# Masked multi-head attention, layer norm, routed expert mixing, batch norm over graphs

A Trainium2 kernel in raw Bass, and a series of changes to it. Each change is traced through the code, then its result is given.

The kernel walks sixteen graphs through sixteen slots of four attention steps each; while graph b attends, the `-` tasks of `TASKS` finish graph b−1 (projection, layer norm, routing, expert, mixing) and the `+` tasks start the Q and K of graph b+1. The tensor engine fills two `p_bank` banks in turn, and the scalar and vector engines empty them, those of Q, K, `X-` and `S-` as high and low parts for later products. The pool engine folds rows of `att` into partial sums, and the sync queue issues the loads, the stores and the Q/K stacking. Most hand-overs are semaphore counts that grow per graph, computed by `wait` as `per * b + more`. A final phase normalises the kept rows over all graphs and reuses `att`, `stage`, `adj_t`, `x1` and `v` as load buffers.

## The inputs

The reference program's inputs, by name, type and shape:

~~~text
x: float32 [16, 512, 512]
adj: float32 [16, 512, 512]
L0_gnn_Wq: float32 [512, 512]
L0_gnn_Wk: float32 [512, 512]
L0_gnn_Wv: float32 [512, 512]
L0_gnn_Wo: float32 [512, 512]
L1_gnn_router_w: float32 [512, 4]
L1_gnn_router_b: float32 [4]
L1_gnn_expert_w: float32 [4, 512, 512]
L1_gnn_bn_gamma: float32 [4, 512]
L1_gnn_bn_beta: float32 [4, 512]
~~~

## The kernel

This version passes the check below. Parts that the changes do not touch are left out, as marked.

~~~python
from contextlib import ExitStack
import concourse.bass as bass
from concourse import mybir
P = 128
F32 = mybir.dt.float32
F32R = mybir.dt.float32r
I32 = mybir.dt.int32
ALU = mybir.AluOpType
ACT = mybir.ActivationFunctionType
AX = mybir.AxisListType
EPS = 1e-5
HEADS = 16
HG = 4
LEAD = 8
EXP_LEAD = 6
TASKS = {
    0: [("V", 0), ("V", 1)],
    1: [("V", 2), ("V", 3), ("O-", 0)],
    2: [("Q", 2), ("K", 2), ("O-", 1)],
    3: [("O-", 2), ("O-", 3)],
    4: [("Q", 3)],
    5: [("sum-", 0), ("K", 3)],
    6: [("route-", 0)],
    7: [("X-", 0), ("X-", 1)],
    8: [("S-", 0), ("X-", 2), ("S-", 1)],
    9: [("X-", 3), ("S-", 2)],
    10: [("Q+", 0), ("S-", 3)],
    11: [("M-", 0), ("K+", 0)],
    12: [("M-", 1)],
    13: [("M-", 2)],
    14: [("M-", 3), ("Q+", 1)],
    15: [("K+", 1)],
}
AHEAD = [("Q+", 0), ("K+", 0), ("Q+", 1), ("K+", 1)]
SPLIT_SLOTS = {1: 0, 3: 1, 5: 2, 7: 3, 9: 4}
def build_gnn_layers(nc, x, xT, adj, adjT, wqT, wkT, wvT, woT, router_w, router_b, experts, gammaT, betaT, out):
    B, N, D = x.shape
    NT = N // P
    DT = D // P
    E = experts.shape[0]
    HD = D // HEADS
    GROUPS = HEADS // HG
    UNITS = GROUPS * NT
    STEPS = UNITS * HG
    PAIRS = UNITS // 2
    HALF_SCALE = 0.5 * float(D) ** -0.5
    assert (N, D, E, HD, HG * HD) == (512, 512, 4, 32, P)
    def by_tile(w):
        return w.rearrange("(t p) n -> p t n", p=P)
    ctx = ExitStack()
    with ctx:
        def sb(name, shape, dt=F32):
            return ctx.enter_context(nc.sbuf_tensor(name, shape, dt))
        def pb(name):
            return ctx.enter_context(nc.psum_tensor(name, [P, 512], F32))
        def sem(name):
            return ctx.enter_context(nc.semaphore(name))
        qk_dram = nc.dram_tensor("qk_split", (2, GROUPS, P, 2, DT, P), F32, kind="Internal").ap()
        vo_dram = nc.dram_tensor("vo_split", (2, P, 2, DT, D), F32, kind="Internal").ap()
        ex_dram = nc.dram_tensor("expert_split", (E, P, 2, DT, D), F32, kind="Internal").ap()
        x1_dram = nc.dram_tensor("x1_kept", (B, NT, P, D), F32, kind="Internal").ap()
        mixed_dram = nc.dram_tensor("mixed_kept", (B, DT, P, N), F32, kind="Internal").ap()
# ... lines 63 to 68 left out
        v = sb("v", [P, NT, D])
        xt = sb("xt", [P, 2, DT, N], F32R)
        stage = sb("stage", [P, 4, 512])
        adj_t = sb("adj_t", [P, NT, N])
        x1 = sb("x1", [P, NT, D])
        ot = sb("ot", [P, 2, GROUPS, N], F32R)
        att = sb("att", [P, 4, HG, N])
        pt = sb("pt", [P, HG, NT, 2 * P])
        x1t = sb("x1t", [P, 2, 2, DT, P], F32R)
        sup = sb("sup", [P, 2, NT, D], F32R)
        fold1 = sb("fold1", [P, 256])
        fold2 = sb("fold2", [P, 2, HG, P // 2])
        gam = fold1[:, 0:DT * E].rearrange("p (t e) -> p t e", t=DT)
        bet = fold1[:, DT * E:2 * DT * E].rearrange("p (t e) -> p t e", t=DT)
        bn_raw = sb("bn_raw", [P, B, DT, 6])
        ident = sb("ident", [P, P])
        small = sb("small", [P, 64])
        ones, eps_c = small[:, 0:1], small[:, 1:2]
        rb, iota4 = small[:, 4:8], small[:, 8:12]
# ... lines 88 to 105 left out
        act_v = sem("act_v"); act_mixed = sem("act_mixed"); act_std = sem("act_std")
        act_xt = sem("act_xt"); act_at = sem("act_at")
        dve_logit = sem("dve_logit"); dve_stat = sem("dve_stat"); dve_norm = sem("dve_norm")
        dve_lo = {k: sem("dve_lo_" + k) for k in "QKXS"}
        dve_ot = sem("dve_ot"); dve_y = sem("dve_y"); dve_ln = sem("dve_ln"); dve_pick = sem("dve_pick")
        dve_choice = sem("dve_choice"); dve_applied = sem("dve_applied"); dve_chain = sem("dve_chain")
        dve_x1 = sem("dve_x1"); dve_mean = sem("dve_mean"); dve_route = sem("dve_route")
        dve_bn = sem("dve_bn"); dve_xt = sem("dve_xt"); dve_split = sem("dve_split")
        pool_fold1 = sem("pool_fold1"); pool_halved = sem("pool_halved"); pool_fold2 = sem("pool_fold2"); pool_at = sem("pool_at")
        pool_const = sem("pool_const")
        ld_const = sem("ld_const"); ld_raw = sem("ld_raw"); st_split = sem("st_split")
        ld_qw = sem("ld_qw"); ld_kw = sem("ld_kw"); ld_wv = sem("ld_wv"); ld_wo = sem("ld_wo"); ld_ex = sem("ld_ex")
        ld_xt = sem("ld_xt"); ld_at = sem("ld_at"); ld_x = sem("ld_x")
        ld_adj = [sem(f"ld_adj{t}") for t in range(NT)]
        q_stacked = [sem(f"q_stacked{i}") for i in range(2)]
        k_stacked = [sem(f"k_stacked{i}") for i in range(2)]
        st_x1 = sem("st_x1"); st_mixed = sem("st_mixed")
        dve_bnorm = sem("dve_bnorm"); act_bnorm = sem("act_bnorm")
# ... lines 124 to 129 left out
        def wait(eng, s, b, per, more):
            if isinstance(b, int):
                if per * b + more > 0:
                    eng.wait_ge(s, per * b + more)
            else:
                assert per * 2 + more > 0
                eng.wait_ge(s, b * per + more)
                if eng.engine == mybir.EngineType.SP:
                    settle(eng)
        def settle(eng):
            eng.sem_inc(passed_sp if eng.engine == mybir.EngineType.SP else passed_dve, 1)
        def dram(ap, b, off):
            if isinstance(b, int):
                return ap[b + off]
            rest = " ".join(f"d{i}" for i in range(2, len(ap.shape)))
            return ap[bass.ds(b + off, 1)].rearrange(f"a d1 {rest} -> (a d1) {rest}")
        def present(name, has_prev, has_next, attends):
            if name.endswith("-"):
                return has_prev
            if name.endswith("+"):
                return has_next
            return attends
        def slot_tasks(u, kind):
            return [t for t in TASKS.get(u, []) if present(t[0], *kind)]
        EMPTIED = {2 * (pair + 1): pair for pair in range(-1, PAIRS - 1) if pair != 0}
        EMPTIED[3] = 0
        bank_of = {}
        for k, t in enumerate(t for u in range(UNITS) for t in TASKS[u]):
            bank_of[t] = k % 2
        assert sum(map(len, TASKS.values())) % 2 == 0
        def done_by(b, task):
            name, i = task
# ... lines 162 to 174 left out
        def bank_user_before(task, kind, kind_before):
            at = order.index(task)
            for t in reversed(order[:at]):
                if bank_of[t] == bank_of[task] and present(t[0], *kind):
                    return t, 0
            if kind_before is not None:
                for t in reversed(order):
                    if bank_of[t] == bank_of[task] and present(t[0], *kind_before):
                        return t, 1
            return [t for t in AHEAD if bank_of[t] == bank_of[task]][-1], 1
        def wait_bank(eng, b, task, kind, kind_before):
            t, back = bank_user_before(task, kind, kind_before)
            s, per, more = done_by(b, t)
            wait(eng, s, b, per, more - per * back)
        def plan(u, kind):
            tasks = slot_tasks(u, kind)
            total = 4 * len(tasks)
            steps = []
            for j in range(HG):
                lo, hi = total * j // HG, total * (j + 1) // HG
                steps.append([(tasks[c // 4], c % 4) for c in range(lo, hi)])
            return steps
        def three_pass(eng, bank, lhs, rhs, kt, last):
            eng.matmul(bank, lhs(0), rhs(0), start=(kt == 0), stop=False)
            eng.matmul(bank, lhs(0), rhs(1), start=False, stop=False)
            return eng.matmul(bank, lhs(1), rhs(0), start=False, stop=last)
        def pe_chunk(eng, b, task, c, kind, kind_before):
# ... lines 202 to 220 left out
            elif name == "O-":
                if c == 0 and i == 0:
                    wait(eng, ld_wo, b, 16, 0)
                    wait(eng, dve_ot, b, PAIRS, 0)
                mm = three_pass(eng, bank[:, :], lambda h: ot[:, h, c, i * P:(i + 1) * P],
                                lambda h: slot_b[:, h, c, :], c, c == DT - 1)
# ... lines 227 to 237 left out
            elif name == "X-":
                mm = eng.transpose(bank[:, c * P:(c + 1) * P], x1[:, i, c * P:(c + 1) * P], ident[:, :])
            elif name == "S-":
                if c == 0:
                    wait(eng, dve_lo["X"], b, NT, i + 1 - NT)
                    if i == 0:
                        wait(eng, ld_ex, b, 16, 0)
                mm = three_pass(eng, bank[:, :], lambda h: x1t[:, i % 2, h, c, :], lambda h: slot_a[:, h, c, :],
                                c, c == DT - 1)
            else:
                if c == 0 and i == 0:
                    wait(eng, dve_lo["S"], b, NT, 0)
                    wait(eng, pool_at, b, NT, 0)
                mm = three_pass(eng, bank[:, :], lambda h: sup[:, h, c, i * P:(i + 1) * P],
                                lambda h: slot_b[:, h, c, :], c, c == NT - 1)
            if c == 3:
                mm.then_inc(pe[name.rstrip("+-")], 1)
        def wait_stacked(eng, which, b, g):
            wait(eng, (q_stacked, k_stacked)[which][g % 2], b, GROUPS // 2 * 256, (g // 2 + 1) * 256)
        def pe_scores(eng, b, r):
            u, j = divmod(r, HG)
            g, t = divmod(u, NT)
            if j == 0 and t == 0:
                wait_stacked(eng, 0, b, g)
                wait_stacked(eng, 1, b, g)
            wait(eng, dve_logit, b, STEPS, r - 1)
            eng.matmul(s_bank[r % 2][:, :], q_stack[:, g % 2, j, t * P:(t + 1) * P], k_stack[:, g % 2, j, :],
                       start=True, stop=True).then_inc(pe["score"], 1)
        def pe_turn(eng, b, r):
            u, j = divmod(r, HG)
            wait(eng, dve_norm, b, STEPS, r + 1)
            wait(eng, act_pt, b, STEPS, r - 1)
            for m in range(NT):
                mm = eng.transpose(t_bank[r % 2][:, m * P:(m + 1) * P],
                                   att[:, u % 4, j, m * P:(m + 1) * P], ident[:, :])
            mm.then_inc(pe["turn"], 1)
        def pe_pv(eng, b, u):
            pair, g = u // 2, u // NT
            wait(eng, act_pt, b, STEPS, 4 * u + 4)
            wait(eng, dve_ot, b, PAIRS, pair - 1)
            wait(eng, act_v, b, NT, NT)
            for m in range(NT):
                for j in range(HG):
                    head = g * HG + j
                    mm = eng.matmul(o_bank[pair % 2][j * HD:(j + 1) * HD, 0:2 * P],
                                    v[:, m, head * HD:(head + 1) * HD], pt[:, j, m, :],
                                    start=(m == 0), stop=(m == NT - 1), tile_position=(0, j * HD))
            mm.then_inc(pe["pv"], 1)
        def pe_slot(eng, b, u, kind, kind_before):
            attends, has_next = kind[2], kind[1]
# ... lines 288 to 298 left out
        def act_task(eng, b, task, kind):
            name, i = task
            bank = p_bank[bank_of[task]]
            if name[0] in "QK":
# ... lines 303 to 306 left out
                eng.activation(qk_t[:, which, 0, :], bank[:, :], ACT.Copy,
                               scale=HALF_SCALE if which == 0 else 1.0).then_inc(act_hi[name[0]], 1)
            elif name == "V":
                wait(eng, pe["V"], b, NT, i + 1)
                if i == 0:
                    wait(eng, pe["pv"], b, PAIRS, 0)
                eng.activation(v[:, i, :], bank[:, :], ACT.Copy).then_inc(act_v, 1)
            elif name == "X-":
                wait(eng, pe["X"], b, NT, i + 1 - NT)
                wait(eng, pe["S"], b, NT, i - 1 - NT)
                eng.activation(x1t[:, i % 2, 0, :, :].rearrange("p t n -> p (t n)"), bank[:, :],
                               ACT.Copy).then_inc(act_hi["X"], 1)
            elif name == "S-":
                wait(eng, pe["S"], b, NT, i + 1 - NT)
                if i == 0:
                    wait(eng, pe["M"], b, DT, -DT)
                    if isinstance(b, int) and b == 1:
                        eng.wait_ge(st_split, 16 * SPLIT_STORES)
                eng.activation(sup[:, 0, i, :], bank[:, :], ACT.Copy).then_inc(act_hi["S"], 1)
            elif name == "M-":
                wait(eng, pe["M"], b, DT, i + 1 - DT)
                if i == 0:
                    wait(eng, pe["X"], b, NT, 0)
                    wait(eng, st_x1, b, 16, 0)
                eng.activation(x1[:, i, :], bank[:, :], ACT.Copy).then_inc(act_mixed, 1)
        def act_exp_step(eng, b, r):
            u, j = divmod(r, HG)
            wait(eng, dve_logit, b, STEPS, r + 1)
            wait(eng, pool_fold1, b, STEPS, r + 1)
            eng.activation(att[:, u % 4, j, :], att[:, u % 4, j, :], ACT.Exp, bias=nmax[:, u % 4, j:j + 1],
                           scale=-1.0, accum_out=rsum[:, u % 4, j:j + 1]).then_inc(act_exp, 1)
        def act_ot_hi(eng, b, pair):
            g, half = divmod(pair % PAIRS, 2)
            wait(eng, pe["pv"], b, PAIRS, pair + 1)
            if pair == 0:
                wait(eng, pe["O"], b, NT, 2 - NT)
            elif pair == 1:
                wait(eng, pe["O"], b, NT, 0)
            eng.activation(ot[:, 0, g, half * 256:half * 256 + 256], o_bank[pair % 2][:, 0:256],
                           ACT.Copy).then_inc(act_ot, 1)
        def act_slot(eng, b, u, kind, kind_before):
            has_prev, has_next, attends = kind
# ... lines 349 to 352 left out
            if u == 4 and has_prev:
                wait(eng, pe["O"], b, NT, 0)
                wait(eng, ld_at, b, 16, 0)
                eng.activation(slot_b[:, 0, :, :], stage[:, :, :], ACT.Copy).then_inc(act_at, 1)
            if u == 9 and has_next:
                wait(eng, pe["K"], b, GROUPS, GROUPS)
                wait(eng, pe["Q"], b, GROUPS, GROUPS)
                wait(eng, ld_xt, b, 16, 32)
                eng.activation(xt[:, 0, :, :], stage[:, :, :], ACT.Copy).then_inc(act_xt, 1)
            if u in EMPTIED and (attends if u else has_prev):
                act_ot_hi(eng, b, EMPTIED[u])
            for j in range(HG):
                r = HG * u + j
                if attends and r >= 0:
                    wait(eng, pe["turn"], b, STEPS, r + 1)
                    if u % 2 == 0 and j == 0:
                        wait(eng, pe["pv"], b, PAIRS, u // 2)
                    eng.activation(pt[:, j, :, (u % 2) * P:(u % 2 + 1) * P],
                                   t_bank[r % 2][:, :].rearrange("p (m n) -> p m n", m=NT),
                                   ACT.Copy).then_inc(act_pt, 1)
                e = r + EXP_LEAD
                if e >= 0 and ((attends and e < STEPS) or (has_next and e >= STEPS)):
# ... lines 375 to 378 left out
        def dve_logits(eng, b, r):
            u, j = divmod(r, HG)
            t = u % NT
            wait(eng, pe["score"], b, STEPS, r + 1)
            if j == 0:
                if u % UNITS < NT:
                    wait(eng, ld_adj[t], b, 16, 16 * (1 + u // UNITS))
                wait(eng, pe["turn"], b, STEPS, 4 * (u - 4) + 4)
            if not isinstance(b, int):
                settle(eng)
# ... lines 389 to 391 left out
        def dve_stats(eng, b, u):
            wait(eng, pool_fold2, b, STEPS, HG * (u + 1))
            wait(eng, dve_norm, b, STEPS, HG * u)
            eng.tensor_reduce(total[:, :], fold2[:, u % 2, :, :], AX.X, ALU.add).then_inc(dve_stat, 1)
            wait(eng, act_exp, b, STEPS, HG * (u + 1))
            wait(eng, dve_stat, b, 4 * UNITS, 4 * u + 1)
            eng.scalar_tensor_tensor(out=live[:, :], in0=total[:, :], scalar=0.0, in1=nmax[:, u % 4, :],
                                     op0=ALU.not_equal, op1=ALU.logical_or).then_inc(dve_stat, 1)
            eng.reciprocal(rinv[:, :], rsum[:, u % 4, :]).then_inc(dve_stat, 1)
            wait(eng, dve_stat, b, 4 * UNITS, 4 * u + 3)
            eng.tensor_tensor(rinv[:, :], rinv[:, :], live[:, :], ALU.mult).then_inc(dve_stat, 1)
            wait(eng, dve_stat, b, 4 * UNITS, 4 * u + 4)
        def dve_normalise(eng, b, r):
            u, j = divmod(r, HG)
            eng.tensor_scalar(att[:, u % 4, j, :], att[:, u % 4, j, :], rinv[:, j:j + 1], None,
                              ALU.mult).then_inc(dve_norm, 1)
        def dve_low(eng, dst, src, hi, scale=1.0):
            if scale == 1.0:
                return eng.tensor_tensor(dst, src, hi.bitcast(F32), ALU.subtract)
            return eng.scalar_tensor_tensor(out=dst, in0=src, scalar=scale, in1=hi.bitcast(F32), op0=ALU.mult,
                                            op1=ALU.subtract)
        def dve_task(eng, b, task, kind):
            name, i = task
            bank = p_bank[bank_of[task]]
            if name[0] in "QK":
# ... lines 417 to 419 left out
                dve_low(eng, qk_t[:, which, 1, :], bank[:, :], qk_t[:, which, 0, :],
                        HALF_SCALE if which == 0 else 1.0).then_inc(dve_lo[name[0]], 1)
            elif name == "O-":
                wait(eng, pe["O"], b, NT, i + 1 - NT)
                wait(eng, ld_x, b, 16, 0)
                eng.tensor_tensor(x1[:, i, :], bank[:, :], x1[:, i, :], ALU.add).then_inc(dve_y, 1)
                wait(eng, dve_y, b, NT, i + 1 - NT)
                eng.bn_stats(ln_raw[:, i, :], x1[:, i, :]).then_inc(dve_ln, 1)
                wait(eng, dve_ln, b, 8, 2 * i + 1 - 8)
                settle(eng)
                eng.bn_aggr(ln_mv[:, i, :], ln_raw[:, i, :]).then_inc(dve_ln, 1)
            elif name == "sum-":
                wait(eng, pe["sum"], b, 1, 0)
                eng.tensor_scalar(xmean[:, :], bank[:, 0:DT], 1.0 / N, None, ALU.mult).then_inc(dve_mean, 1)
            elif name == "route-":
                wait(eng, pe["route"], b, 1, 0)
                eng.tensor_tensor(rt[:, 0, :], bank[:, 0:E], rb[:, :], ALU.add).then_inc(dve_route, 1)
                wait(eng, dve_route, b, 4, -3)
                eng.tensor_reduce(rt[:, 1, 0:1], rt[:, 0, :], AX.X, ALU.max).then_inc(dve_route, 1)
# ... lines 439 to 441 left out
                wait(eng, dve_route, b, 4, -1)
                eng.tensor_tensor(rt[:, 3, :], rt[:, 2, :], iota4[:, :], ALU.add).then_inc(dve_route, 1)
            elif name in ("X-", "S-"):
                k = name[0]
                wait(eng, act_hi[k], b, NT, i + 1 - NT)
                if k == "X":
                    dve_low(eng, x1t[:, i % 2, 1, :, :].rearrange("p t n -> p (t n)"), bank[:, :],
                            x1t[:, i % 2, 0, :, :].rearrange("p t n -> p (t n)")).then_inc(dve_lo["X"], 1)
                else:
                    dve_low(eng, sup[:, 1, i, :], bank[:, :], sup[:, 0, i, :]).then_inc(dve_lo["S"], 1)
            elif name == "M-":
                wait(eng, act_mixed, b, DT, i + 1 - DT)
                row = slice(b - 1, b) if isinstance(b, int) else bass.ds(b - 1, 1)
                eng.bn_stats(bn_raw[:, row, i, :].rearrange("p o s -> p (o s)"), x1[:, i, :]).then_inc(dve_bn, 1)
        def dve_choose(eng, b):
            wait(eng, dve_route, b, 4, 0)
            eng.tensor_reduce(rt[:, 1, 1:2], rt[:, 3, :], AX.X, ALU.min).then_inc(dve_pick, 1)
            wait(eng, dve_pick, b, 3, -2)
            eng.tensor_scalar(pick[:, :], rt[:, 1, 1:2], float(E), float(E - 1), ALU.add,
                              ALU.min).then_inc(dve_pick, 1)
            eng.tensor_scalar(rt[:, 2, :], iota4[:, :], float(E), None, ALU.subtract).then_inc(dve_pick, 1)
            wait(eng, dve_pick, b, 3, 0)
            row = slice(b - 1, b) if isinstance(b, int) else bass.ds(b - 1, 1)
            eng.tensor_scalar(chosen[:, row, :], rt[:, 2:3, :], rt[:, 1, 1:2], None,
                              ALU.is_equal).then_inc(dve_choice, 1)
        def dve_slot(eng, b, u, kind, kind_before):
            has_prev, has_next, attends = kind
            work = plan(u, kind) if u >= 0 else [[]] * HG
            if u == 9 and has_next:
                wait(eng, act_xt, b, 1, 2)
                dve_low(eng, xt[:, 1, :, :], stage[:, :, :], xt[:, 0, :, :]).then_inc(dve_xt, 1)
            if u in EMPTIED and (attends if u else has_prev):
                pair = EMPTIED[u]
                g, half = divmod(pair % PAIRS, 2)
                wait(eng, act_ot, b, PAIRS, pair + 1)
                dve_low(eng, ot[:, 1, g, half * 256:half * 256 + 256], o_bank[pair % 2][:, 0:256],
                        ot[:, 0, g, half * 256:half * 256 + 256]).then_inc(dve_ot, 1)
            for j in range(HG):
                r = HG * u + j
# ... lines 481 to 501 left out
        def pool_slot(eng, b, u, kind, kind_before):
            has_prev, has_next, attends = kind
            for j in range(HG):
                r = HG * u + j + LEAD
                if (attends and r < STEPS) or (has_next and r >= STEPS):
                    uu, jj = divmod(r, HG)
                    wait(eng, dve_logit, b, STEPS, r + 1)
                    wait(eng, pool_fold2, b, STEPS, r)
                    a = att[:, uu % 4, jj, :]
                    eng.tensor_tensor(fold1[:, :], a[:, 0:256], a[:, 256:512], ALU.add).then_inc(pool_fold1, 1)
                    wait(eng, pool_fold1, b, STEPS, r + 1)
                    eng.tensor_tensor(fold1[:, 0:P], fold1[:, 0:P], fold1[:, P:2 * P],
                                      ALU.add).then_inc(pool_halved, 1)
                    wait(eng, pool_halved, b, STEPS, r + 1)
                    if jj == 0:
                        wait(eng, dve_stat, b, 4 * UNITS, 4 * (uu - 2) + 1)
                    eng.tensor_tensor(fold2[:, uu % 2, jj, :], fold1[:, 0:P // 2], fold1[:, P // 2:P],
                                      ALU.add).then_inc(pool_fold2, 1)
            if has_prev and 4 <= u < 4 + NT:
                t = u - 4
                if t == 0:
                    wait(eng, act_at, b, 1, 0)
                eng.tensor_tensor(slot_b[:, 1, t, :], stage[:, t, :], slot_b[:, 0, t, :].bitcast(F32),
                                  ALU.subtract).then_inc(pool_at, 1)
        def stack(eng, b, which, g):
            src_sem_hi, src_sem_lo = act_hi["QK"[which]], dve_lo["QK"[which]]
            wait(eng, src_sem_hi, b, GROUPS, g + 1)
            wait(eng, src_sem_lo, b, GROUPS, g + 1)
            wait(eng, pe["score"], b, STEPS, NT * HG * (g - 1))
            dst = (q_stack, k_stack)[which][:, g % 2]
            done = (q_stacked, k_stacked)[which][g % 2]
            for block in range(4):
                part = block // 2 if which == 0 else block % 2
                for j in range(HG):
                    eng.dma_start(dst[block * HD:(block + 1) * HD, j, :].bitcast(F32),
                                  qk_t[j * HD:(j + 1) * HD, which, part, :].bitcast(F32)).then_inc(done, 16)
        def load_qk_w(eng, b, which, g):
            wait(eng, pe["QK"[which]], b, GROUPS, g)
            eng.dma_start(qk_w[:, which].bitcast(F32), qk_dram[which, g % GROUPS]).then_inc((ld_qw, ld_kw)[which], 16)
        def sp_slot(eng, b, u, kind, kind_before):
            has_prev, has_next, attends = kind
            if u == 0:
                if attends:
                    stack(eng, b, 1, 1)
                if has_prev:
                    wait(eng, act_xt, b, 1, 1 if attends else 0)
                    wait(eng, dve_xt, b, 1, 1 if attends else 0)
                    eng.dma_start(stage[:, :, :], dram(adjT, b, -1).rearrange("(t p) n -> p t n", p=P))\
                        .then_inc(ld_at, 16)
# ... lines 551 to 560 left out
                if u == 7:
                    stack(eng, b, 1, 3)
            if has_next:
                if u == 7:
                    load_qk_w(eng, b, 0, 4)
                    load_qk_w(eng, b, 1, 4)
                if u == 10:
                    stack(eng, b, 0, 4)
                    load_qk_w(eng, b, 0, 5)
                if u == 11:
                    stack(eng, b, 1, 4)
                    load_qk_w(eng, b, 1, 5)
                if u == 14:
                    stack(eng, b, 0, 5)
                    load_qk_w(eng, b, 0, 6)
            if has_prev:
                if u == 5:
                    wait(eng, dve_x1, b, NT, 0)
                    eng.dma_start(dram(x1_dram, b, -1).rearrange("t p n -> p t n"), x1[:, :, :]).then_inc(st_x1, 16)
                if u == 6:
                    wait(eng, dve_pick, b, 3, -1)
# ... lines 582 to 588 left out
            if u == 8 and has_next:
                wait(eng, pool_at, b, NT, 0)
                wait(eng, act_at, b, 1, 0)
                wait(eng, act_xt, b, 1, 1)
                wait(eng, dve_xt, b, 1, 1)
                eng.dma_start(stage[:, :, :], dram(xT, b, 1).rearrange("(t p) n -> p t n", p=P)).then_inc(ld_xt, 16)
            if 11 <= u <= 14 and has_next:
                t = u - 11
                wait(eng, dve_logit, b, STEPS, HG * (3 * NT + t + 1))
                eng.dma_start(adj_t[:, t, :], dram(adj, b, 1)[t * P:(t + 1) * P, :]).then_inc(ld_adj[t], 16)
            if u == 12 and has_next:
                wait(eng, pe["S"], b, NT, 0)
                if not has_prev:
                    wait(eng, pe["V"], b, NT, NT)
                eng.dma_start(slot_a[:].bitcast(F32), vo_dram[0]).then_inc(ld_wv, 16)
            if has_prev and u >= 12:
                i = u - 12
                wait(eng, act_mixed, b, DT, i + 1 - DT)
                eng.dma_start(dram(mixed_dram, b, -1)[i], x1[:, i, :]).then_inc(st_mixed, 16)
            if u == 15 and attends:
                wait(eng, pe["M"], b, DT, 0)
                if not has_prev:
                    eng.wait_ge(st_split, 16 * SPLIT_STORES)
                eng.dma_start(slot_b[:].bitcast(F32), vo_dram[1]).then_inc(ld_wo, 16)
                wait(eng, st_mixed, b, 16 * DT, 0)
                wait(eng, dve_bn, b, DT, 0)
                eng.dma_start(x1[:, :, :], dram(x, b, 0).rearrange("(t p) n -> p t n", p=P)).then_inc(ld_x, 16)
        raw_buf = [att[:, 0], att[:, 1]]
        hilo_buf = [att[:, 2:4], pt[:, :].rearrange("p a b c -> p (a b c)").rearrange("p (h t n) -> p h t n", h=2, t=4)]
        early = [by_tile(wqT), by_tile(wkT), by_tile(wvT)]
        late = [by_tile(woT)] + [by_tile(experts[e]) for e in range(E)]
        sup_w = sup[:].bitcast(F32)
        SPLIT_STORES = 4 + 4 + 1 + 1 + E
        def dve_split_weights(eng, raw, hilo, n):
            eng.tensor_copy(hilo[:, 0].bitcast(F32R), raw).then_inc(dve_split, 1)
            eng.wait_ge(dve_split, 2 * n + 1)
            eng.tensor_tensor(hilo[:, 1].bitcast(F32R), raw, hilo[:, 0], ALU.subtract).then_inc(dve_split, 1)
        FIRST, MID, LAST, TAIL = (False, True, True), (True, True, True), (True, False, True), (True, False, False)
# ... lines 627 to 639 left out
                slot(eng, B - 1, u, LAST, MID)
            for u in range(UNITS):
                slot(eng, B, u, TAIL, LAST)
        y_buf = [att[:, i] for i in range(4)]
        z_buf = [stage, adj_t, x1, v]
        back_bank = [p_bank[0], p_bank[1], t_bank[0], t_bank[1], s_bank[0], s_bank[1], o_bank[0], o_bank[1]]
        bn_all = fold2[:, :].rearrange("p a b c -> p (a b c)")
        bn_s = bn_all[:, 0:2 * B * DT].rearrange("p (s b t) -> p s b t", s=2, b=B)
        tmp = bn_all[:, P:4 * P]
        bn_tmp = tmp[:, 0:B * DT].rearrange("p (b t) -> p b t", b=B)
        bn_sum = tmp[:, 64:64 + 2 * E * DT].rearrange("p (s e t) -> p s e t", s=2, e=E)
        bn_cnt = tmp[:, 96:96 + E]
        bn_scale = tmp[:, 128:128 + E * DT].rearrange("p (e t) -> p e t", e=E)
        bn_shift = tmp[:, 144:144 + E * DT].rearrange("p (e t) -> p e t", e=E)
        bn_w1 = tmp[:, 160:160 + E * DT].rearrange("p (e t) -> p e t", e=E)
        g_scale = tmp[:, 192:192 + B * DT].rearrange("p (b t) -> p b t", b=B)
        g_shift = tmp[:, 256:256 + B * DT].rearrange("p (b t) -> p b t", b=B)
# ... lines 657 to 659 left out
        def _(sp):
# ... lines 661 to 677 left out
            load_qk_w(sp, 0, 1, 0)
            sp.dma_start(slot_a[:].bitcast(F32), vo_dram[0]).then_inc(ld_wv, 16)
            for t in range(NT):
                sp.dma_start(adj_t[:, t, :], adj[0, t * P:(t + 1) * P, :]).then_inc(ld_adj[t], 16)
# ... lines 682 to 687 left out
            def late_weights(u):
                if u in SPLIT_SLOTS:
                    n = SPLIT_SLOTS[u]
                    if n == 0:
                        sp.dma_start(x1[:, :, :], late[0]).then_inc(ld_raw, 16)
                    sp.wait_ge(dve_split, 6 + 2 * (n + 1))
                    sp.dma_start(vo_dram[1] if n == 0 else ex_dram[n - 1], sup_w).then_inc(st_split, 16)
                    if n + 1 < len(late):
                        sp.dma_start(x1[:, :, :], late[n + 1]).then_inc(ld_raw, 16)
            graphs(sp, sp_slot, in_first=late_weights)
            sp.wait_ge(pool_fold2, B * STEPS)
            sp.dma_start(gam[:, :, :], gammaT.rearrange("(t p) e -> p t e", p=P)).then_inc(ld_const, 16)
            sp.dma_start(bet[:, :, :], betaT.rearrange("(t p) e -> p t e", p=P)).then_inc(ld_const, 16)
            sp.wait_ge(st_x1, 16 * B)
            sp.wait_ge(st_mixed, 16 * DT * B)
            sp.wait_ge(act_mixed, DT * B)
            sp.wait_ge(dve_bn, DT * B)
            for i in range(4):
                sp.dma_start(y_buf[i], mixed_dram[i].rearrange("t p n -> p t n")).then_inc(f_loadm[i], 16)
                sp.dma_start(z_buf[i][:, :, :], x1_dram[i].rearrange("t p n -> p t n")).then_inc(f_loadx[i], 16)
            def mixed_next(k, i):
                wait(sp, pe_back, k, 4 * NT, NT * (i + 1))
                sp.dma_start(y_buf[i], dram(mixed_dram, 4 * k, i + 4).rearrange("t p n -> p t n"))\
                    .then_inc(f_loadm[i], 16)
            def store(k, i):
                wait(sp, dve_out, k, 4 * NT, NT * (i + 1))
                sp.dma_start(dram(out, 4 * k, i).rearrange("(t p) n -> p t n", p=P), z_buf[i][:, :, :])\
                    .then_inc(f_store[i], 16)
            def x1_next(k, i):
                wait(sp, f_store[i], k, 16, 16)
                sp.dma_start(z_buf[i][:, :, :], dram(x1_dram, 4 * k, i + 4).rearrange("t p n -> p t n"))\
                    .then_inc(f_loadx[i], 16)
# ... lines 720 to 736 left out
        def _(pool):
            pool.memset(ident[:, :], 0.0).then_inc(pool_const, 1)
            pool.memset(ones[:, :], 1.0).then_inc(pool_const, 1)
            pool.memset(eps_c[:, :], EPS).then_inc(pool_const, 1)
            for e in range(E):
                pool.memset(iota4[:, e:e + 1], float(e)).then_inc(pool_const, 1)
            pool.wait_ge(pool_const, 3 + E)
            pool.affine_select(out=ident[:, :], in_=ident[:, :], compare_op=ALU.not_equal, fill=1.0, base=0,
                               pattern=[[-1, P]], channel_multiplier=1).then_inc(pool_const, 1)
            graphs(pool, pool_slot)
        @block.scalar
        def _(act):
            act.wait_ge(pool_const, 4 + E)
            act.wait_ge(ld_xt, 16)
            act.activation(xt[:, 0, :, :], stage[:, :, :], ACT.Copy).then_inc(act_xt, 1)
            for task in AHEAD:
                act_task(act, -1, task, FIRST)
# ... lines 754 to 757 left out
            def relu(b, i):
                for t in range(DT):
                    at = slice(b + i, b + i + 1) if isinstance(b, int) else bass.ds(b + i, 1)
                    act.activation(y_buf[i % 4][:, t, :], y_buf[i % 4][:, t, :], ACT.Relu,
                                   bias=g_shift[:, at, t], scale=g_scale[:, at, t]).then_inc(act_relu, 1)
            def deviation(count):
                act.wait_ge(dve_fln, count)
                act.activation(ln_std[:, :], ln_mv[:, :, 1], ACT.Sqrt, bias=eps_c[:, :]).then_inc(act_fstd, 1)
# ... lines 766 to 768 left out
            with act.Fori(0, B // 4 - 1) as k:
                for i in range(4):
                    act.wait_ge(f_loadm[(i + 1) % 4], k * 16 + (16 if i < 3 else 32))
                    relu(k * 4, i + 1)
                    deviation(k * (8 * NT) + 2 * NT * (i + 1))
# ... lines 774 to 779 left out
        def _(dve):
            for n in range(3):
# ... lines 782 to 785 left out
                if n == 0:
                    dve.wait_ge(act_xt, 1)
                    dve_low(dve, xt[:, 1, :, :], stage[:, :, :], xt[:, 0, :, :]).then_inc(dve_xt, 1)
            for task in AHEAD:
                dve_task(dve, -1, task, FIRST)
# ... lines 791 to 793 left out
            def late_weights(u):
                if u in SPLIT_SLOTS:
                    n = SPLIT_SLOTS[u]
                    dve.wait_ge(ld_raw, 16 * (3 + n + 1))
                    if n:
                        dve.wait_ge(st_split, 16 * (9 + n))
                    dve_split_weights(dve, x1[:, :, :], sup_w, 3 + n)
            graphs(dve, dve_slot, in_first=late_weights)
            chain = [0]
            def link(ins):
                chain[0] += 1
                ins.then_inc(dve_chain, 1)
                dve.wait_ge(dve_chain, chain[0])
            dve.wait_ge(ld_const, 64)
            dve.wait_ge(dve_bn, DT * B)
            dve.wait_ge(dve_choice, B)
            sums, squares = bn_s[:, 0], bn_s[:, 1]
# ... lines 811 to 850 left out
            with dve.Fori(0, B // 4) as k:
                for i in range(4):
                    z = z_buf[i]
                    dve.wait_ge(f_loadx[i], k * 16 + 16)
                    for t in range(NT):
                        dve.wait_ge(pe_back, k * (4 * NT) + NT * i + t + 1)
                        dve.tensor_tensor(z[:, t, :], back_bank[(NT * i + t) % 8][:, :], z[:, t, :],
                                          ALU.add).then_inc(dve_res, 1)
                        dve.wait_ge(dve_res, k * (4 * NT) + 8 + NT * i + t + 1)
                        dve.bn_stats(ln_raw[:, t, :], z[:, t, :]).then_inc(dve_fln, 1)
                        dve.wait_ge(dve_fln, k * (8 * NT) + 2 * (NT * i + t) + 1)
                        settle(dve)
# ... lines 863 to 870 left out
        def _(eng):
            eng.wait_ge(pool_const, 4 + E)
            eng.wait_ge(ld_const, 32)
            for n, task in enumerate(AHEAD):
# ... lines 875 to 882 left out
                for c in range(DT):
                    mm = three_pass(eng, p_bank[bank_of[task]][:, :], lambda h: qk_w[:, which, h, c, :],
                                    lambda h: xt[:, h, c, :], c, c == DT - 1)
                mm.then_inc(pe[task[0][0]], 1)
            graphs(eng, pe_slot)
            with eng.Fori(0, B // 4) as k:
                for i in range(4):
                    eng.wait_ge(act_relu, k * (4 * DT) + DT * (i + 1))
                    for t in range(NT):
                        eng.wait_ge(dve_res, k * (4 * NT) + NT * i + t + 1)
                        for c in range(DT):
                            mm = eng.transpose(back_bank[(NT * i + t) % 8][:, c * P:(c + 1) * P],
                                               y_buf[i][:, c, t * P:(t + 1) * P], ident[:, :])
                        mm.then_inc(pe_back, 1)
_OUT = (16, 512, 512)
def kernel(**inputs):
# ... lines 899 to 901 left out
    def flip(a):
        return np.ascontiguousarray(np.swapaxes(np.asarray(a), -1, -2))
# ... lines 904 to 915 left out
    for name, a in laid:
        arrays[f"in_{name}"] = a
        args.append(nc.dram_tensor(f"in_{name}", a.shape, mybir.dt.from_np(a.dtype), kind="ExternalInput").ap())
    args.append(nc.dram_tensor("out_0", _OUT, F32, kind="ExternalOutput").ap())
# ... lines 920 to 923 left out
~~~

## The check

Each version is built for the chip and then run in the instruction-level simulator with its race detector on. The run must end, and the outputs must be finite and agree with the reference within bounds. A version can fail by a data race (a PSUM bank conflict among them), a semaphore race, a deadlock, NaN or inf, wrong values, a read of memory that it has not written, or a refusal by the build. The simulator fills memory that was never written with NaN and refuses most reads of bytes that still belong to an earlier tile.

## Change 1, to the kernel above

~~~diff
--- before.py
+++ after.py
@@ -701,7 +701,6 @@
             sp.wait_ge(st_x1, 16 * B)
             sp.wait_ge(st_mixed, 16 * DT * B)
             sp.wait_ge(act_mixed, DT * B)
-            sp.wait_ge(dve_bn, DT * B)
             for i in range(4):
                 sp.dma_start(y_buf[i], mixed_dram[i].rearrange("t p n -> p t n")).then_inc(f_loadm[i], 16)
                 sp.dma_start(z_buf[i][:, :, :], x1_dram[i].rearrange("t p n -> p t n")).then_inc(f_loadx[i], 16)
~~~

The change removes the sync engine's wait for `dve_bn` to reach `DT * B` before the first loads into `y_buf` and `z_buf` of the final phase. Two things are to be checked: whether the last graph's `bn_stats` reads of `x1` are ordered before the load into `z_buf[2]`, and whether the remaining waits order every other last use of `att`, `stage`, `adj_t` and `v` before its load.

In `TAIL`, b = 16, slots 11 to 14 run the last graph's four `M-` tasks. The scalar engine copies row i into `x1[:, i, :]` and raises `act_mixed`. Two readers wait on that count: the store behind `st_mixed`, and the vector engine's `bn_stats`, which raises `dve_bn`. `if u == 15 and attends:` is false in `TAIL`, so the `dve_bn` wait there is not issued.

What remains beside `pool_fold2` is `st_x1` 256, `st_mixed` 1024 and `act_mixed` 64. These count stores and copies. `act_mixed` permits `bn_stats` to start; none of the three says that it ended. `z_buf[2]` is `x1`, so its load overwrites rows, from row 0 on, that the four `bn_stats` may still be reading.

`att` is covered by `pool_fold2` 1024 and by its transposes, `v` by `pe_pv`. Both precede `M-` on the tensor engine, whose matmuls complete in program order (the Trainium skill, TensorE page), and `act_mixed` 64 needs `pe["M"]` 64. `M-` waits for `pool_at`, which covers `stage`; the folds wait for `dve_logit`, which covers `adj_t`. The load into `x1` alone is a data race.

Verdict: it fails with a data race.

Result: the version failed with a data race.

~~~text
RaceCondition: Single-core race (core 0)
WRITE(x1) without proper synchronization with prior op READ(x1) which is DVE instruction #4989, but this WRITE is only synchronized with DVE instructions through #4988. The current op is SDMA packets on HWDGE queue of SP (qSPDynamicHW) engines 0,1,2,3,4,5,6,7,8,9,10,11,12,13,14,15 (#2447 on engine 0).
Prior Instruction I-7699 : DVE BNStats wait:S[act_mixed]>=61 out=[dt.float32@bn_raw_set+360:[[384, 128], [1, 6]]] in=[dt.float32@x1_set:[[2048, 128], [1, 512]]]  update:S[dve_bn]++1
Current Instruction I-1084 :  SP DMACopy out=[dt.float32@x1_set:[[2048, 128], [512, 4], [1, 512]]] in=[dt.float32@x1_kept_set+524288:[[512, 128], [65536, 4], [1, 512]]] queue=qSPDynamicHW mode=Copy oob_is_err=True cce_op=AluOpType.bypass single_packet=False ant_dge_precooked=True  update:S[f_loadx2]+=16
~~~

## Change 2, to the kernel above

~~~diff
--- before.py
+++ after.py
@@ -564,13 +564,13 @@
                 if u == 7:
                     load_qk_w(eng, b, 0, 4)
                     load_qk_w(eng, b, 1, 4)
-                if u == 10:
+                if u == 11:
                     stack(eng, b, 0, 4)
                     load_qk_w(eng, b, 0, 5)
-                if u == 11:
+                if u == 12:
                     stack(eng, b, 1, 4)
                     load_qk_w(eng, b, 1, 5)
-                if u == 14:
+                if u == 15:
                     stack(eng, b, 0, 5)
                     load_qk_w(eng, b, 0, 6)
             if has_prev:
~~~

The change issues `stack(eng, b, 0, 4)`, `stack(eng, b, 1, 4)` and `stack(eng, b, 0, 5)`, each with the `load_qk_w` after it, one slot later in `sp_slot`. Two things are to be checked: whether `q_stacked` and `k_stacked` still reach the counts `pe_scores` awaits without a cycle through the sync queue, and whether `qk_w` and `qk_t` are refilled in step with their readers.

Each `stack` issues 16 DMAs of 16, so 256 on one `q_stacked` or `k_stacked`. `stack(eng, b, 1, 4)` now stands behind slot 11's `adj_t` reload, which waits for `dve_logit` 64b+52. That needs scores 0 to 51, the newest from group 3, so it does not need group 4. `stack(eng, b, 0, 5)` now stands behind slot 14's `dve_logit` 64b+64 and `act_mixed` 4b−1. Group 5's scores also need `stack(eng, b, 1, 1)`, issued in slot 0 of the next graph and so already behind both waits. No score comes to wait on itself.

`stack` carries its waits on `act_hi`, `dve_lo` and `pe["score"]` along, and `load_qk_w(eng, b, 0, 5)` still waits for `pe["Q"]` 4b+5, the end of `("Q+", 0)` reading `qk_w`. The six calls keep their mutual order, so each count still stands for the same transfer. The refills fall in slots 11, 12 and 15; their readers are in slots 14, 15 and the next graph's 2. The `adj_t` reloads and the mixed store that now go first wait on their own `dve_logit` and `act_mixed`.

Verdict: it passes the check.

Result: the version passed the check.

## Change 3, on top of change 2

This one passes the check and is taken as given; later changes start from it.

~~~diff
--- before.py
+++ after.py
@@ -28,8 +28,8 @@
     11: [("M-", 0), ("K+", 0)],
     12: [("M-", 1)],
     13: [("M-", 2)],
-    14: [("M-", 3), ("Q+", 1)],
-    15: [("K+", 1)],
+    14: [("Q+", 1)],
+    15: [("M-", 3), ("K+", 1)],
 }
 AHEAD = [("Q+", 0), ("K+", 0), ("Q+", 1), ("K+", 1)]
 SPLIT_SLOTS = {1: 0, 3: 1, 5: 2, 7: 3, 9: 4}
@@ -74,10 +74,11 @@
         ot = sb("ot", [P, 2, GROUPS, N], F32R)
         att = sb("att", [P, 4, HG, N])
         pt = sb("pt", [P, HG, NT, 2 * P])
-        x1t = sb("x1t", [P, 2, 2, DT, P], F32R)
+        x1t = sb("x1t", [P, 2, DT, P], F32R)
         sup = sb("sup", [P, 2, NT, D], F32R)
+        mixed = sb("mixed", [P, N])
         fold1 = sb("fold1", [P, 256])
-        fold2 = sb("fold2", [P, 2, HG, P // 2])
+        fold2 = sb("fold2", [P, 2, HG, P])
         gam = fold1[:, 0:DT * E].rearrange("p (t e) -> p t e", t=DT)
         bet = fold1[:, DT * E:2 * DT * E].rearrange("p (t e) -> p t e", t=DT)
         bn_raw = sb("bn_raw", [P, B, DT, 6])
@@ -111,7 +112,7 @@
         dve_choice = sem("dve_choice"); dve_applied = sem("dve_applied"); dve_chain = sem("dve_chain")
         dve_x1 = sem("dve_x1"); dve_mean = sem("dve_mean"); dve_route = sem("dve_route")
         dve_bn = sem("dve_bn"); dve_xt = sem("dve_xt"); dve_split = sem("dve_split")
-        pool_fold1 = sem("pool_fold1"); pool_halved = sem("pool_halved"); pool_fold2 = sem("pool_fold2"); pool_at = sem("pool_at")
+        pool_fold1 = sem("pool_fold1"); pool_fold2 = sem("pool_fold2"); pool_at = sem("pool_at")
         pool_const = sem("pool_const")
         ld_const = sem("ld_const"); ld_raw = sem("ld_raw"); st_split = sem("st_split")
         ld_qw = sem("ld_qw"); ld_kw = sem("ld_kw"); ld_wv = sem("ld_wv"); ld_wo = sem("ld_wo"); ld_ex = sem("ld_ex")
@@ -242,7 +243,7 @@
                     wait(eng, dve_lo["X"], b, NT, i + 1 - NT)
                     if i == 0:
                         wait(eng, ld_ex, b, 16, 0)
-                mm = three_pass(eng, bank[:, :], lambda h: x1t[:, i % 2, h, c, :], lambda h: slot_a[:, h, c, :],
+                mm = three_pass(eng, bank[:, :], lambda h: x1t[:, h, c, :], lambda h: slot_a[:, h, c, :],
                                 c, c == DT - 1)
             else:
                 if c == 0 and i == 0:
@@ -313,8 +314,8 @@
                 eng.activation(v[:, i, :], bank[:, :], ACT.Copy).then_inc(act_v, 1)
             elif name == "X-":
                 wait(eng, pe["X"], b, NT, i + 1 - NT)
-                wait(eng, pe["S"], b, NT, i - 1 - NT)
-                eng.activation(x1t[:, i % 2, 0, :, :].rearrange("p t n -> p (t n)"), bank[:, :],
+                wait(eng, pe["S"], b, NT, i - NT)
+                eng.activation(x1t[:, 0, :, :].rearrange("p t n -> p (t n)"), bank[:, :],
                                ACT.Copy).then_inc(act_hi["X"], 1)
             elif name == "S-":
                 wait(eng, pe["S"], b, NT, i + 1 - NT)
@@ -325,10 +326,9 @@
                 eng.activation(sup[:, 0, i, :], bank[:, :], ACT.Copy).then_inc(act_hi["S"], 1)
             elif name == "M-":
                 wait(eng, pe["M"], b, DT, i + 1 - DT)
-                if i == 0:
-                    wait(eng, pe["X"], b, NT, 0)
-                    wait(eng, st_x1, b, 16, 0)
-                eng.activation(x1[:, i, :], bank[:, :], ACT.Copy).then_inc(act_mixed, 1)
+                wait(eng, st_mixed, b, 16 * DT, 16 * (i - DT))
+                wait(eng, dve_bn, b, DT, i - DT)
+                eng.activation(mixed[:, :], bank[:, :], ACT.Copy).then_inc(act_mixed, 1)
         def act_exp_step(eng, b, r):
             u, j = divmod(r, HG)
             wait(eng, dve_logit, b, STEPS, r + 1)
@@ -445,14 +445,14 @@
                 k = name[0]
                 wait(eng, act_hi[k], b, NT, i + 1 - NT)
                 if k == "X":
-                    dve_low(eng, x1t[:, i % 2, 1, :, :].rearrange("p t n -> p (t n)"), bank[:, :],
-                            x1t[:, i % 2, 0, :, :].rearrange("p t n -> p (t n)")).then_inc(dve_lo["X"], 1)
+                    dve_low(eng, x1t[:, 1, :, :].rearrange("p t n -> p (t n)"), bank[:, :],
+                            x1t[:, 0, :, :].rearrange("p t n -> p (t n)")).then_inc(dve_lo["X"], 1)
                 else:
                     dve_low(eng, sup[:, 1, i, :], bank[:, :], sup[:, 0, i, :]).then_inc(dve_lo["S"], 1)
             elif name == "M-":
                 wait(eng, act_mixed, b, DT, i + 1 - DT)
                 row = slice(b - 1, b) if isinstance(b, int) else bass.ds(b - 1, 1)
-                eng.bn_stats(bn_raw[:, row, i, :].rearrange("p o s -> p (o s)"), x1[:, i, :]).then_inc(dve_bn, 1)
+                eng.bn_stats(bn_raw[:, row, i, :].rearrange("p o s -> p (o s)"), mixed[:, :]).then_inc(dve_bn, 1)
         def dve_choose(eng, b):
             wait(eng, dve_route, b, 4, 0)
             eng.tensor_reduce(rt[:, 1, 1:2], rt[:, 3, :], AX.X, ALU.min).then_inc(dve_pick, 1)
@@ -510,12 +510,9 @@
                     a = att[:, uu % 4, jj, :]
                     eng.tensor_tensor(fold1[:, :], a[:, 0:256], a[:, 256:512], ALU.add).then_inc(pool_fold1, 1)
                     wait(eng, pool_fold1, b, STEPS, r + 1)
-                    eng.tensor_tensor(fold1[:, 0:P], fold1[:, 0:P], fold1[:, P:2 * P],
-                                      ALU.add).then_inc(pool_halved, 1)
-                    wait(eng, pool_halved, b, STEPS, r + 1)
                     if jj == 0:
                         wait(eng, dve_stat, b, 4 * UNITS, 4 * (uu - 2) + 1)
-                    eng.tensor_tensor(fold2[:, uu % 2, jj, :], fold1[:, 0:P // 2], fold1[:, P // 2:P],
+                    eng.tensor_tensor(fold2[:, uu % 2, jj, :], fold1[:, 0:P], fold1[:, P:2 * P],
                                       ALU.add).then_inc(pool_fold2, 1)
             if has_prev and 4 <= u < 4 + NT:
                 t = u - 4
@@ -604,14 +601,14 @@
             if has_prev and u >= 12:
                 i = u - 12
                 wait(eng, act_mixed, b, DT, i + 1 - DT)
-                eng.dma_start(dram(mixed_dram, b, -1)[i], x1[:, i, :]).then_inc(st_mixed, 16)
+                eng.dma_start(dram(mixed_dram, b, -1)[i], mixed[:, :]).then_inc(st_mixed, 16)
             if u == 15 and attends:
                 wait(eng, pe["M"], b, DT, 0)
+                wait(eng, pe["X"], b, NT, 0)
+                wait(eng, st_x1, b, 16, 0)
                 if not has_prev:
                     eng.wait_ge(st_split, 16 * SPLIT_STORES)
                 eng.dma_start(slot_b[:].bitcast(F32), vo_dram[1]).then_inc(ld_wo, 16)
-                wait(eng, st_mixed, b, 16 * DT, 0)
-                wait(eng, dve_bn, b, DT, 0)
                 eng.dma_start(x1[:, :, :], dram(x, b, 0).rearrange("(t p) n -> p t n", p=P)).then_inc(ld_x, 16)
         raw_buf = [att[:, 0], att[:, 1]]
         hilo_buf = [att[:, 2:4], pt[:, :].rearrange("p a b c -> p (a b c)").rearrange("p (h t n) -> p h t n", h=2, t=4)]
~~~

## Change 4, on top of change 3

~~~diff
--- before.py
+++ after.py
@@ -640,9 +640,9 @@
         y_buf = [att[:, i] for i in range(4)]
         z_buf = [stage, adj_t, x1, v]
         back_bank = [p_bank[0], p_bank[1], t_bank[0], t_bank[1], s_bank[0], s_bank[1], o_bank[0], o_bank[1]]
-        bn_all = fold2[:, :].rearrange("p a b c -> p (a b c)")
-        bn_s = bn_all[:, 0:2 * B * DT].rearrange("p (s b t) -> p s b t", s=2, b=B)
-        tmp = bn_all[:, P:4 * P]
+        bn_s = fold2[:, 0].rearrange("p a b -> p (a b)")[:, 0:2 * B * DT]\
+            .rearrange("p (s b t) -> p s b t", s=2, b=B)
+        tmp = fold2[:, 1].rearrange("p a b -> p (a b)")
         bn_tmp = tmp[:, 0:B * DT].rearrange("p (b t) -> p b t", b=B)
         bn_sum = tmp[:, 64:64 + 2 * E * DT].rearrange("p (s e t) -> p s e t", s=2, e=E)
         bn_cnt = tmp[:, 96:96 + E]
@@ -698,7 +698,6 @@
             sp.wait_ge(st_x1, 16 * B)
             sp.wait_ge(st_mixed, 16 * DT * B)
             sp.wait_ge(act_mixed, DT * B)
-            sp.wait_ge(dve_bn, DT * B)
             for i in range(4):
                 sp.dma_start(y_buf[i], mixed_dram[i].rearrange("t p n -> p t n")).then_inc(f_loadm[i], 16)
                 sp.dma_start(z_buf[i][:, :, :], x1_dram[i].rearrange("t p n -> p t n")).then_inc(f_loadx[i], 16)
~~~

The change places `bn_s` and `tmp` in separate halves of `fold2` and removes the sync engine's wait on `dve_bn` before the final-phase loads. Two things are to be checked: whether the remaining waits order every last-graph access to `x1` and the other `y_buf` and `z_buf` memory before its load, and whether the new `bn_s` and `tmp` views hold all their slices without overlap.

In the version it starts from, `M-` copies into `mixed`, and `bn_stats` reads `mixed[:, :]`, which is in neither `y_buf` nor `z_buf`. `dve_bn` therefore counts no access to a loaded buffer. `x1` is last read by the store that follows `dve_x1` 64, awaited as `st_x1` 256, and by the `X-` transposes. Those precede `M-` on the tensor engine, where matmuls complete in program order (the Trainium skill, TensorE page), and `act_mixed` 64 needs `pe["M"]` 64.

The same count covers the transposes of `att`, which waited for `dve_norm`, and `pe_pv`'s reads of `v`. The folds of `att` are counted by `pool_fold2` 1024; they wait for `dve_logit`, which gates `adj_t` too. `stage` is read up to `pool_at` 64, which `("M-", 0)` awaits. Every load is ordered without `dve_bn`, and the vector engine keeps its own `dve.wait_ge(dve_bn, DT * B)` before the statistics.

Each half of `fold2` is 4 × 128 = 512 columns. `bn_s` takes 2 × 16 × 4 = 128 of the first. In the second the slices are 0–64, 64–96, 96–100, 128–144, 144–160, 160–176, 192–256, 256–320 and 320–384: disjoint and inside 512.

Verdict: it passes the check.

Result: the version passed the check.
